# A change to a kernel

A Trainium2 kernel in raw Bass. Each change is traced through the code before it is run; then its result is given, and at the end why.

## The inputs

From the reference program:

~~~python
kernel_name = 'mk_decoder_postln_d2_seqx_r4_6eb10c'
~~~

The reference program's inputs, by name, type and shape:

~~~text
x: float32 [8, 256, 256]
ctx_1024: float32 [8, 256, 256]
fside_BxSxS2_0: float32 [8, 256, 256]
mask_BxS2_bf1: bool [8, 256]
mask_BxSxS2_ik1: int32 [8, 256, 256]
L0_attn_W: float32 [768, 256]
L0_attn_b: float32 [768]
L0_xattn_Wq: float32 [256, 256]
L0_xattn_Wk: float32 [256, 256]
L0_xattn_Wv: float32 [256, 256]
L0_xattn_Wo: float32 [256, 256]
L0_xattn_bo: float32 [256]
L0_xattn_g1: float32 [256]
L0_xattn_b1: float32 [256]
L0_xattn_g2: float32 [256]
L0_xattn_b2: float32 [256]
L0_ffn_n1_w: float32 [256]
L0_ffn_n2_w: float32 [256]
L0_ffn_wq: float32 [256, 256]
L0_ffn_wk: float32 [256, 256]
L0_ffn_wv: float32 [256, 256]
L0_ffn_wo: float32 [256, 256]
L0_ffn_qn_w: float32 [16]
L0_ffn_kn_w: float32 [16]
L0_ffn_gate_w: float32 [4, 256]
L0_ffn_e0_up: float32 [512, 256]
L0_ffn_e0_down: float32 [256, 512]
L0_ffn_e1_w1: float32 [512, 256]
L0_ffn_e1_w2: float32 [512, 256]
L0_ffn_e1_down: float32 [256, 512]
L0_ffn_e2_l1: float32 [512, 256]
L0_ffn_e2_l2: float32 [512, 512]
L0_ffn_e2_l3: float32 [512, 512]
L0_ffn_e2_l4: float32 [256, 512]
L0_ffn_e3_down: float32 [256, 256]
L0_ffn_e3_up: float32 [512, 256]
L0_ffn_e3_out: float32 [256, 512]
L1_attn_ln_w: float32 [256]
L1_attn_ln_b: float32 [256]
L1_attn_Wq: float32 [256, 256]
L1_attn_bq: float32 [256]
L1_attn_Wk: float32 [256, 256]
L1_attn_bk: float32 [256]
L1_attn_Wv: float32 [256, 256]
L1_attn_bv: float32 [256]
L1_attn_Wo: float32 [256, 256]
L1_attn_bo: float32 [256]
L1_xattn_wq_k: float32 [256, 256]
L1_xattn_wq_b: float32 [256]
L1_xattn_wk_k: float32 [256, 256]
L1_xattn_wk_b: float32 [256]
L1_xattn_wv_k: float32 [256, 256]
L1_xattn_wv_b: float32 [256]
L1_xattn_wo_k: float32 [256, 256]
L1_xattn_wo_b: float32 [256]
L1_ffn_wg: float32 [256, 8]
L1_ffn_w1: float32 [8, 256, 1024]
L1_ffn_b1: float32 [8, 1024]
L1_ffn_w2: float32 [8, 1024, 256]
L1_ffn_b2: float32 [8, 256]
~~~

## The kernel

This version passes the check below. Parts that the changes do not touch are left out, as marked.

~~~python
from contextlib import ExitStack
import numpy as np
import concourse.bass as bass
from concourse import mybir
F32 = mybir.dt.float32
F32R = mybir.dt.float32r
BF16 = mybir.dt.bfloat16
I32 = mybir.dt.int32
U32 = mybir.dt.uint32
U8 = mybir.dt.uint8
ALU = mybir.AluOpType
ACT = mybir.ActivationFunctionType
AX = mybir.AxisListType
P = 128
B, S, C = 8, 256, 256
H, D = 16, 16
CC = C // P
TT = S // P
PAIRS = H // 2
LAYERS = 5
STREAMS = 2
HID = 512
E1, DFF, CAP = 8, 1024, int(1.25 * B * S / 8)
KEEP = 192
SKIP = C - KEEP
Q_PARTS = (0, 0, 1)
K_PARTS = (0, 1, 0)
ROWS = D * len(Q_PARTS)
SHIFT = 2
MASK_ROW = ROWS + SHIFT
HALF = P // 2
LOW = -1.0e30
CAUSAL = (0, 2)
SELF_LN = (1, 2, 3)
class Signal:
    def __init__(self, name, sem, known, step=1):
        self.name, self.sem, self.known, self.step, self.count = name, sem, known, step, 0
    def __call__(self, *label):
        key = self.name, self.known["part"], label
        self.count += self.step
        assert self.known["pass"] or not label or key not in self.known, key
        self.known[key] = self.count
        return self.sem, self.step
    def at(self, *label):
        key = self.name, self.known["part"], label
        assert not self.known["pass"] or key in self.known, key
        return self.sem, self.known.get(key, self.step)
def build(nc, t, known):
    known["part"] = "first"
    outer = ExitStack()
    with outer:
        x5_dram = nc.dram_tensor("x5_rows", [B * S, C], F32, kind="Internal").ap()
        slots_dram = nc.dram_tensor("slot_rows", [E1 * CAP, C], F32, kind="Internal").ap()
        expert_dram = nc.dram_tensor("expert_rows", [E1 * CAP, C], F32, kind="Internal").ap()
        with ExitStack() as ctx:
            attention_layers(nc, ctx, t, known, x5_dram)
        known["part"] = "routed"
        with ExitStack() as ctx:
            routed_mixture(nc, ctx, t, known, x5_dram, slots_dram, expert_dram)
START, PARTS, SHIFTED, EXP = -1, PAIRS, PAIRS + 1, PAIRS + 2
OVER = {0: 0, 1: 1, 2: 0, 3: 1, 4: 1}
def schedule():
# ... lines 63 to 80 left out
    def begin(s, places=(0, 0, 0, 0, 2, 0, 1, SHIFTED, SHIFTED)):
        steps = (("ones", s, 0, 0), ("load", s, 0, "ctx"), ("load", s, 0, "x"), ("context", s, 0, 0), ("TC", s, 0, 0), ("T", s, 0, 0),
                 ("q", s, 0, 0), ("k", s, 0, 0), ("split", s, 0, 0))
        at = {}
        for place, step in zip(places, steps):
            at.setdefault(place, []).append(step)
        return at
    def merged(*ats):
        return {place: sum([at.get(place, []) for at in ats], []) for at in ats for place in at}
    def after_experts(s, places):
        steps = [("stat", s, "f", 0), ("norm", s, "f", 0)] + [(x, s, 3, 0) for x in ("T", "q", "k", "again", "split")]
        return {p: [x] for p, x in zip(places, steps)}
# ... lines 93 to 112 left out
    def experts(s, other, names):
        places = PLACES[len(names)]
        for n, (name, e) in enumerate(names):
            yield (name, s, 2, e)
            for k in places[n]:
                yield from other.get(k, ())
    FIRST = [("e2a", 0), ("e3b", 0), ("e2b", 0), ("down", 3), ("e2c", 0), ("e1a", 0), ("down", 2), ("e1b", 0),
             ("down", 1)]
    SECOND = [("e0", 0), ("e2a", 0), ("e3a", 0), ("down", 0), ("e2b", 0), ("e3b", 0), ("e2c", 0), ("down", 3),
              ("e1a", 0), ("down", 2), ("e1b", 0), ("down", 1)]
    PLACES = {9: [[START], [2], [3], [4, 5], [7], [SHIFTED], [], [], []],
# ... lines 124 to 143 left out
def attention_layers(nc, ctx, t, known, x5_dram):
    def sb(name, shape, dt=F32):
        return ctx.enter_context(nc.sbuf_tensor(name, shape, dt))
    work, signals = [], []
    def signal(name, step=1):
        sem = ctx.enter_context(nc.semaphore(name))
        work.append(sem)
        signals.append(Signal(name, sem, known, step))
        return signals[-1]
# ... lines 153 to 161 left out
    sum_cols = sb("sum_cols", [P, 32])
# ... lines 163 to 178 left out
    X = [sb(f"x{s}", [P, TT, C]) for s in range(STREAMS)]
    HB = [sb(f"h{s}", [P, TT, C]) for s in range(STREAMS)]
    HT = [sb(f"hT{s}", [P, CC, S]) for s in range(STREAMS)]
    T = [sb(f"t{s}", [P, TT, C]) for s in range(STREAMS)]
    QK = [sb(f"qk{s}", [P, 2, CC, S]) for s in range(STREAMS)]
    SP = sb("split", [P, 4, CC * S], F32R)
    QKS = [sb(f"stack{s}", [P, H // 2, 2, S], F32R) for s in range(STREAMS)]
    V = [sb(f"v{s}", [P, TT, H, 32]) for s in range(STREAMS)]
    GP = [sb(f"gp{s}", [P, TT, S]) for s in range(STREAMS)]
    NQ = [sb(f"nq{s}", [P, TT, S], BF16) for s in range(STREAMS)]
    NK = [sb(f"nk{s}", [P, TT, S], BF16) for s in range(STREAMS)]
    PR = sb("probs", [P, 5, 2, TT, S])
    HIDDEN = [PR[:, k, :, :, :].rearrange("p a b c -> p (a b) c") for k in range(5)]
    mr_u8 = [sb(f"mr_u8{s}", [1, S], U8) for s in range(STREAMS)]
    m_row = [sb(f"m_row{s}", [1, S], F32R) for s in range(STREAMS)]
    ST = [sb(f"st{s}", [P, TT, 6]) for s in range(STREAMS)]
    MV = [sb(f"mv{s}", [P, TT, 2]) for s in range(STREAMS)]
    VE = [sb(f"ve{s}", [P, 2, TT]) for s in range(STREAMS)]
    RSTD = [sb(f"rstd{s}", [P, 2, TT]) for s in range(STREAMS)]
    MX = [sb(f"mx{s}", [P, TT, 2, PAIRS]) for s in range(STREAMS)]
    MB = [sb(f"max_parts{s}", [P, TT, 2, SHIFT, H // 2]) for s in range(STREAMS)]
    MT = [sb(f"mT{s}", [SHIFT * H, S], F32R) for s in range(STREAMS)]
    RS = [sb(f"rs{s}", [P, TT, H]) for s in range(STREAMS)]
    NT = [HB[s][0:2 * H, 0, :] for s in range(STREAMS)]
    GT = [sb(f"gt{s}", [P, 10, TT, 4]) for s in range(STREAMS)]
    GM = [sb(f"gmx{s}", [P, 6, TT]) for s in range(STREAMS)]
    SLOT = [ctx.enter_context(nc.psum_tensor(f"slot{i}", [P, TT, S], F32)) for i in range(4)]
    BANK = [ctx.enter_context(nc.psum_tensor(f"bank{i}", [P, 2, S], F32)) for i in range(4)]
    bank_filled = signal("bank_filled")
    slot_filled = signal("slot_filled")
    mixed = signal("mixed")
    act_read = signal("act_read")
    dve_read = signal("dve_read")
    exped = signal("exped")
    maxed = signal("maxed")
    dve_step = signal("dve_step")
    act_step = signal("act_step")
    pool_step = signal("pool_step")
# ... lines 217 to 226 left out
    consts_in = ctx.enter_context(nc.semaphore("consts_in"))
    weights_in = [ctx.enter_context(nc.semaphore(f"weights_in{l}")) for l in range(LAYERS + 1)]
    arrived = ctx.enter_context(nc.semaphore("arrived"))
    rounds_ended = ctx.enter_context(nc.semaphore("rounds_ended"))
    released = ctx.enter_context(nc.semaphore("released"))
    COL = {n: i for i, n in enumerate(
        ["g1", "b1", "g2", "b2", "n1", "n2", "lw", "lb", "bqA", "bkA", "bqD", "bkD", "bqE", "bkE", "qn"])}
    GAIN = {1: ("g1", "b1"), 2: ("n1", None), 3: ("lw", "lb"), "f": ("n2", None)}
    QB = {0: "bqA", 3: "bqD", 4: "bqE"}
    KB = {0: "bkA", 3: "bkD", 4: "bkE"}
    def col(name, c=0):
        i = 2 * COL[name] + c
        return cols[:, i:i + 1]
    VROW = {0: 0, 3: 2, 4: 4}
    OROW = {1: 1, 3: 3, 4: 5}
# ... lines 242 to 249 left out
    CONSTS = [(ident, "ident"), (rope_swap, "rope_swap"), (head_sum, "head_sum"), (head_spread, "head_spread"), (rope_cos, "rope_cos"),
              (rope_sin, "rope_sin"), (cols, "cols"), (rows, "rows"), (gate, "gate"), (prefer, "prefer")]
    EXPERTS = [(up0, "up0"), (l1, "l1"), (l2, "l2"), (downs, "downs"), (down3, "down3"), (l3, "l3"), (up3, "up3"),
               (up1a, "up1a"), (up1b, "up1b")]
    with nc.Block() as block:
        @block.sync
        def _(sp):
            sp.dma_start(X[0][:, 0, 0:P], t["causal_q"]).then_inc(consts_in, 16)
            sp.dma_start(X[0][:, 1, 0:P], t["causal_k"]).then_inc(consts_in, 16)
            for dst, name in CONSTS:
                sp.dma_start(dst.ap(), t[name]).then_inc(consts_in, 16)
            sp.dma_start(proj[:, 0:3, :, :], t["proj"][:, 0:3, :, :]).then_inc(weights_in[0], 16)
            sp.wait_ge(consts_in, 16 * (len(CONSTS) + 2))
        @block.gpsimd
        def _(pool):
            pool.memset(neg_half[:, :, :], -0.5)
            pool.memset(eps_col[:, :], eps_f)
            pool.memset(sum_cols[:, 0:D], 0.0)
            pool.memset(sum_cols[:, D:32], 1.0)
        @block.vector
        def _(dve):
            for s in range(STREAMS):
                dve.memset(QKS[s][:, :, 0, :].bitcast(F32), 1.0)
                for a in range(2):
                    dve.memset(QKS[s][HALF * a + 32:HALF * a + HALF, :, 1, :].bitcast(F32), 1.0)
            dve.wait_ge(consts_in, 16 * (len(CONSTS) + 2))
            dve.tensor_copy(ident_b[:, :], ident[:, :])
            dve.tensor_copy(causal_q[:, :], X[0][:, 0, 0:P])
            dve.tensor_copy(causal_k[:, :], X[0][:, 1, 0:P])
            for name in ("bqA", "bqD", "bqE", "qn"):
                at = cols[:, 2 * COL[name]:2 * COL[name] + (1 if name == "qn" else 2)]
                dve.tensor_scalar(at, at, 0.25, None, ALU.mult)
    block = ctx.enter_context(nc.Block())
    ROUNDS = B // STREAMS
    FIRST, ROUND = schedule()
    def start(part):
        known["part"] = part
        for s in signals:
            s.count = 0
    def finish(eng, parts):
        eng.drain()
        eng.sem_inc(arrived, 1)
        eng.wait_ge(released, parts)
    def shift_transfer(s, a):
        return (QKS[s][HALF * a + ROWS:HALF * a + ROWS + SHIFT, :, 0, :].bitcast(F32),
                MT[s][a * SHIFT * PAIRS:(a + 1) * SHIFT * PAIRS, :].bitcast(F32))
    def carried(s, l):
        return (s, l) == (0, 0)
    def bank_of(*label):
        return BANK[known.get(("bank", known["part"], label), 0)]
    def slot_of(*label):
        return SLOT[known.get(("slot", known["part"], label), 0)]
    def mixing(s, l, p):
        return mixed.at(s, l, p) if p % 2 == 0 else bank_filled.at("o", s, l, p // 2)
    READER = {"T": act_read, "TC": act_read, "q": act_read, "k": act_read, "neg": act_read, "sums": act_read, "q2": dve_read, "k2": dve_read, "o": act_read,
              "y": dve_read, "yT": act_read, "w": dve_read, "gate": dve_read, "e0": act_read, "e1a": act_read,
              "e1b": dve_read, "e2a": act_read, "e2b": act_read, "e2c": act_read, "e3a": act_read, "e3b": act_read,
              "down": dve_read}
    def reader(label):
        kind, s, l = label[:3]
        if kind == "v":
            return dve_read if l in VROW else act_read
        return READER[kind]
    @block.tensor
    def _(pe):
        last_in_bank = [None] * 4
        last_in_slot = [None] * len(SLOT)
        turns = {"bank": 0, "slot": 0}
        def bank(*label):
            at = turns["bank"] % 4
            turns["bank"] += 1
            if last_in_bank[at] is not None:
                pe.wait_ge(*reader(last_in_bank[at]).at(*last_in_bank[at]))
            last_in_bank[at] = label
            known["bank", known["part"], label] = at
            return BANK[at]
        def slot(phase, *label):
            k = turns["slot"] % len(SLOT)
            turns["slot"] += 1
            if last_in_slot[k] is not None:
                was, lab = last_in_slot[k]
                pe.wait_ge(*(maxed if was == "max" else exped).at(*lab))
            last_in_slot[k] = (phase, label)
            known["slot", known["part"], (phase, *label)] = k
            return SLOT[k]
        def transposes(label, src):
            ps = bank(*label)
            for c in range(CC):
                for tt in range(TT):
                    mm = pe.transpose(ps[:, c, tt * P:(tt + 1) * P], src[:, tt, c * P:(c + 1) * P], ident[:, :])
            mm.then_inc(*bank_filled(*label))
        def turn(s, l):
            if l == 0:
                pe.wait_ge(*x_in[s].at())
                transposes(("T", s, l), X[s])
                return
            pe.wait_ge(*dve_step.at("h", s, l))
            transposes(("T", s, l), X[s] if l == 4 else HB[s])
        def turn_context(s):
            pe.wait_ge(*dve_step.at("hc", s))
            transposes(("TC", s, 0), HB[s])
        def source(s, l):
            if l == 1:
                if s == 1:
                    pe.wait_ge(*act_read.at("TC", s, 0))
                return GP[s]
            if l == 4:
                pe.wait_ge(*ctx_in[s].at(4))
                return T[s]
            return HT[s]
        def project(kind, s, l, w, src):
            ps = bank(kind, s, l)
            for co in range(CC):
                for ci in range(CC):
                    mm = pe.matmul(ps[:, co, :], proj[:, w, ci, co * P:(co + 1) * P], src[:, ci, :],
                                   start=ci == 0, stop=ci == CC - 1)
            mm.then_inc(*bank_filled(kind, s, l))
        def project_rows(kind, s, l, w, src):
            ps = bank(kind, s, l)
            for tt in range(TT):
                for ci in range(CC):
                    mm = pe.matmul(ps[:, tt, :], src[:, ci, tt * P:(tt + 1) * P], proj[:, w, ci, :],
                                   start=ci == 0, stop=ci == CC - 1)
            mm.then_inc(*bank_filled(kind, s, l))
        def rotary_partners(s, l):
            for n, kind in enumerate(("q", "k")):
                pe.wait_ge(*act_read.at(kind, s, l))
                ps = bank(kind + "2", s, l)
                pe.matmul(ps[:, :, :], rope_swap[:, :], QK[s][:, n, :, :], start=True, stop=True)\
                    .then_inc(*bank_filled(kind + "2", s, l))
        def head_sums(s):
            ps = bank("sums", s, 2)
            pe.wait_ge(*act_step.at("sqk", s))
            for n in range(2):
                for c in range(CC):
                    mm = pe.matmul(ps[0:2 * H, 0, :], head_sum[:, n * CC + c, :], (HB, T)[n][s][:, c, :],
                                   start=n + c == 0, stop=n * CC + c == 2 * CC - 1)
            mm.then_inc(*bank_filled("sums", s, 2))
        def spread_inverses(s):
            pe.wait_ge(*dve_step.at("inverse", s))
            for n, kind in enumerate(("q", "k")):
                ps = bank(kind + "2", s, 2)
                for c in range(CC):
                    mm = pe.matmul(ps[:, c, :], head_spread[:, n * CC + c, :], NT[s], start=True, stop=True)
                mm.then_inc(*bank_filled(kind + "2", s, 2))
# ... lines 395 to 421 left out
        def turn_maxima(s, l):
            ps = bank("neg", s, l)
            pe.wait_ge(*dve_step.at("parts", s, l))
            for qt in range(TT):
                mm = pe.transpose(ps[0:SHIFT * H, 0, qt * P:(qt + 1) * P],
                                  MB[s][:, qt, :, :, :].rearrange("p a b c -> p (a b c)"), ident[:, :])
            mm.then_inc(*bank_filled("neg", s, l))
# ... lines 429 to 439 left out
                                  start=kt == 0, stop=False, skip_group_check=True)
            elif l == 4:
                for a in range(2):
                    pe.matmul(ps[a][:, :, :], ident_b[:, :], NK[s][:, :, :], start=True, stop=False)
            for kt in range(TT):
                q0 = kt * P if l in CAUSAL else 0
                for a, h in enumerate(heads):
                    mm = pe.matmul(ps[a][:, kt, q0:S], keys(s, h, rows)[:, kt * P:(kt + 1) * P],
                                   queries(s, h, rows)[:, q0:S], start=l in (1, 3), stop=l in (1, 3) or kt == TT - 1,
                                   skip_group_check=l in CAUSAL)
                    if kt == TT - 1:
                        mm.then_inc(*slot_filled("exp", s, l, h))
        def mix_values(s, l, p):
            if p == 0:
                pe.wait_ge(*reader(("v", s, l)).at("v", s, l))
            if p % 2 == 0:
                bank("o", s, l, p // 2)
            pe.wait_ge(*exped.at(s, l, 2 * p + 1))
            if l == 4:
                pe.wait_ge(*dve_step.at("weighted", s, p))
                pe.wait_ge(*pool_step.at("weighted", s, p))
            k = p % 3
            for a in range(2):
                h = 2 * p + a
                row = 32 * (h % 4)
                out = bank_of("o", s, l, p // 2)[row:row + 32, 0, :]
                if l == 4:
                    for kt in range(TT):
                        pe.matmul(out, sum_cols[:, :], PR[:, k, a, kt, :], start=kt == 0, stop=False)
                    for kt in range(TT):
                        mm = pe.matmul(out, V[s][:, kt, h, :], PR[:, 3 + p % 2, a, kt, :], start=False,
                                       stop=kt == TT - 1)
                else:
                    for kt in range(TT):
                        q0 = kt * P if l in CAUSAL else 0
                        mm = pe.matmul(out[:, q0:S], V[s][:, kt, h, :], PR[:, k, a, kt, q0:S],
                                       start=kt == 0, stop=kt == TT - 1)
            if p % 2 == 0:
                mm.then_inc(*mixed(s, l, p))
            else:
                mm.then_inc(*bank_filled("o", s, l, p // 2))
        def turn_outputs(s, l, qt):
            if qt == 0:
                pe.wait_ge(*act_read.at("o", s, l, PAIRS // 2 - 1))
            O = QK[s][:, :, :, :].rearrange("p a b c -> p (a b) c")
            ps = bank("y", s, l, qt)
            for g in range(4):
                mm = pe.transpose(ps[:, g // 2, (g % 2) * P:(g % 2 + 1) * P], O[:, g, qt * P:(qt + 1) * P],
                                  ident[:, :])
            mm.then_inc(*bank_filled("y", s, l, qt))
        def expert(kind, s, w, src, kc, halves=2):
            for half in range(halves):
                ps = bank(kind, s, 2, half)
                for j in range(2):
                    o = (2 * half + j) * P
                    for k in range(kc):
                        mm = pe.matmul(ps[:, j, :], w[:, k, o:o + P], src[:, k, :], start=k == 0, stop=k == kc - 1)
                mm.then_inc(*bank_filled(kind, s, 2, half))
        def expert_down(s, e, src):
            ps = bank("down", s, 2, e)
            for tt in range(TT):
                for k in range(4):
                    mm = pe.matmul(ps[:, tt, 0:KEEP], src[:, k, tt * P:(tt + 1) * P], downs[:, e, k, :],
                                   start=k == 0, stop=k == 3)
            mm.then_inc(*bank_filled("down", s, 2, e))
# ... lines 505 to 584 left out
    def _(act):
        free = {k: None for k in range(5)}
        def take(k, reader_is_through):
            if free[k] is not None:
                act.wait_ge(*free[k])
            free[k] = reader_is_through
        def read_turned(kind, s, l, dst, names):
            act.wait_ge(*bank_filled.at(kind, s, l))
            ps = bank_of(kind, s, l)
            if names is None:
                act.activation(dst[:, :, :], ps[:, :, :], ACT.Copy).then_inc(*act_read(kind, s, l))
                return
            gain, bias = names
            for c in range(CC):
                a = act.activation(dst[:, c, :], ps[:, c, :], ACT.Identity, scale=col(gain, c),
                                   bias=col(bias, c) if bias else 0.0)
            a.then_inc(*act_read(kind, s, l))
        def read_projected(kind, s, l):
            n = "qk".index(kind)
            act.wait_ge(*bank_filled.at(kind, s, l))
            if l == 0:
                act.wait_ge(*pool_step.at("nk", s))
            ps = bank_of(kind, s, l)
            scale = 0.25 if kind == "q" and l != 2 else 1.0
            bias = (QB, KB)[n].get(l)
            part = SP[:, 2 * n, :].rearrange("p (c t) -> p c t", c=CC)
            if l == 2:
                act.wait_ge(*pool_step.at("x", s, l))
                act.activation((HB, T)[n][s][:, :, :], ps[:, :, :], ACT.Square).then_inc(*act_step("sq" + kind, s))
            if bias is None:
                if l == 2:
                    scale = col("qn", n)
                else:
                    act.activation(part, ps[:, :, :], ACT.Identity, scale=scale)
                a = act.activation(QK[s][:, n, :, :], ps[:, :, :], ACT.Identity, scale=scale)
            else:
                for c in range(CC):
                    if l != 3:
                        act.activation(part[:, c, :], ps[:, c, :], ACT.Identity, bias=col(bias, c), scale=scale)
                    a = act.activation(QK[s][:, n, c, :], ps[:, c, :], ACT.Identity, bias=col(bias, c), scale=scale)
            a.then_inc(*act_read(kind, s, l))
        def exponentials(s, l, p):
            take(p % 3, mixing(s, l, p))
            for a in range(2):
                h = 2 * p + a
                act.wait_ge(*slot_filled.at("exp", s, l, h))
                ps = slot_of("exp", s, l, h)
                dst = PR[:, p % 3, a, :, :]
                if l in CAUSAL:
                    for kt in range(TT):
                        e = act.activation(dst[:, kt, kt * P:S], ps[:, kt, kt * P:S], ACT.Exp)
                else:
                    e = act.activation(dst, ps[:, :, :], ACT.Exp)
                e.then_inc(*exped(s, l, h))
        def hidden(kind, s, k, func, through, halves=2):
            take(k, through)
            for half in range(halves):
                act.wait_ge(*bank_filled.at(kind, s, 2, half))
                act.activation(HIDDEN[k][:, 2 * half:2 * half + 2, :], bank_of(kind, s, 2, half)[:, :, :], func)\
                   .then_inc(*act_read(kind, s, 2, half))
        def run(steps):
            for k in free:
                free[k] = None
            for step, s, l, n in steps:
# ... lines 649 to 664 left out
                elif step == "shift":
                    act.wait_ge(*bank_filled.at("neg", s, l))
                    act.activation(MT[s][:, :], bank_of("neg", s, l)[0:SHIFT * H, 0, :], ACT.Copy).then_inc(*act_read("neg", s, l))
                    act.wait_ge(*act_read.at("neg", s, l))
                    act.dma_start(*shift_transfer(s, 0)).then_inc(*shift_in[s][0](l))
                elif step == "exp":
                    exponentials(s, l, n)
                elif step == "mix" and n % 2 == 1:
                    act.wait_ge(*bank_filled.at("o", s, l, n // 2))
                    O = QK[s][:, :, :, :].rearrange("p a b c -> p (a b) c")
                    act.activation(O[:, n // 2, :], bank_of("o", s, l, n // 2)[:, 0, :], ACT.Copy).then_inc(*act_read("o", s, l, n // 2))
                elif step == "yT":
                    read_turned("yT", s, l, HT[s], None)
                elif step == "route":
                    act.wait_ge(*dve_step.at("gate_sub", s))
                    act.activation(GT[s][:, 1, :, :], GT[s][:, 0, :, :], ACT.Exp).then_inc(*act_step("gate_exp", s))
                elif step == "e0":
# ... lines 682 to 696 left out
        for l in range(1, LAYERS):
# ... lines 698 to 700 left out
            if l == 2:
                for dst, name in EXPERTS:
                    act.dma_start(dst.ap(), t[name]).then_inc(weights_in[LAYERS], 16)
        finish(act, 1)
        start("round")
# ... lines 706 to 709 left out
    def _(dve):
        def then(ins):
            ins.then_inc(*dve_chain())
            dve.wait_ge(dve_chain.sem, dve_chain.count)
        def later(ins):
            ins.then_inc(*dve_chain())
            return dve_chain.count
        def read(count):
            dve.wait_ge(dve_chain.sem, count)
        def statistics(s, src, label, mean_square):
            for tt in range(TT):
                a = dve.bn_stats(ST[s][:, tt, :], src[:, tt, :])
            then(a)
            for tt in range(TT):
                a = dve.bn_aggr(MV[s][:, tt, :], ST[s][:, tt, :])
            if mean_square:
                then(a)
                then(dve.tensor_tensor(VE[s][:, 0, :], MV[s][:, :, 0], MV[s][:, :, 0], ALU.mult))
                a = dve.tensor_tensor(MV[s][:, :, 1], VE[s][:, 0, :], MV[s][:, :, 1], ALU.add)
            a.then_inc(*dve_step("stat", *label))
        def centred(s, src, dst, which):
            for tt in range(TT):
                a = dve.tensor_scalar(dst[:, tt, :], src[:, tt, :], MV[s][:, tt, 0:1], RSTD[s][:, which, tt:tt + 1],
                                      ALU.subtract, ALU.mult)
            return a
        def normalise(s, l, after):
            dve.wait_ge(*pool_step.at("rstd", s, l))
            if after in SELF_LN:
                centred(s, T[s], HB[s], 1).then_inc(*dve_step("h", s, after))
            else:
                centred(s, T[s], X[s], 0).then_inc(*dve_step("h", s, after))
        def read_values(s, l):
            dve.wait_ge(*bank_filled.at("v", s, l))
            ps = bank_of("v", s, l)
            if l == 4 or s == 1:
                dve.wait_ge(*pool_step.at("v_zeros" if l == 4 else "v_ones", s))
            for tt in range(TT):
                a = dve.tensor_tensor(V[s][:, tt, :, 0:D], ps[:, tt, :].rearrange("p (h d) -> p h d", d=D),
                                      rows[:, VROW[l], :].rearrange("p (h d) -> p h d", d=D), ALU.add)
            a.then_inc(*dve_read("v", s, l))
        def partners(s, l):
            for n, kind in enumerate(("q", "k")):
                dve.wait_ge(*bank_filled.at(kind + "2", s, l))
                dve.wait_ge(*pool_step.at("x", s, l))
                sin = rope_sin[:, :].unsqueeze(1).to_broadcast([P, CC, S])
                dve.tensor_tensor((HB, T)[n][s][:, :, :], bank_of(kind + "2", s, l)[:, :, :], sin, ALU.mult)\
                   .then_inc(*dve_read(kind + "2", s, l))
        def rotate(s, l):
            done = []
            for n, kind in enumerate(("q", "k")):
                dve.wait_ge(*dve_read.at(kind + "2", s, l))
                dve.wait_ge(*pool_step.at("cos" + kind, s, l))
                done.append(later(dve.tensor_tensor(QK[s][:, n, :, :], QK[s][:, n, :, :], (HB, T)[n][s][:, :, :],
                                                    ALU.add)))
            return done
        def normalise_heads(s, l):
            for n, kind in enumerate(("q", "k")):
                dve.wait_ge(*bank_filled.at(kind + "2", s, l))
                dve.wait_ge(*act_read.at(kind, s, l))
                dve.tensor_tensor(QK[s][:, n, :, :], QK[s][:, n, :, :], bank_of(kind + "2", s, l)[:, :, :], ALU.mult)\
                   .then_inc(*dve_read(kind + "2", s, l))
        def split(s, l):
            full = [QK[s][:, n, :, :].rearrange("p a b -> p (a b)") for n in range(2)]
            done = rotate(s, l) if l == 3 else None
            for n, kind in enumerate("qk"):
                if l in (2, 3):
                    if l == 3:
                        read(done[n])
                    else:
                        dve.wait_ge(*dve_read.at(kind + "2", s, l))
                    dve.tensor_copy(SP[:, 2 * n, :], full[n]).then_inc(*dve_step("high " + kind, s, l))
            for n, kind in enumerate("qk"):
                if l in (2, 3):
                    dve.wait_ge(*dve_step.at("high " + kind, s, l))
                else:
                    dve.wait_ge(*act_read.at(kind, s, l))
                a = dve.tensor_tensor(SP[:, 2 * n + 1, :], full[n], SP[:, 2 * n, :], ALU.subtract)
            a.then_inc(*dve_step("split", s, l))
        def maximum(s, l, p):
            for h in (2 * p, 2 * p + 1):
                dve.wait_ge(*slot_filled.at("max", s, l, h))
                ps = slot_of("max", s, l, h)
                if l in CAUSAL:
                    for qt in range(TT):
                        a = dve.tensor_reduce(MX[s][:, qt, h % 2, p:p + 1], ps[:, qt, 0:(qt + 1) * P], AX.X, ALU.max)
                else:
                    a = dve.tensor_reduce(MX[s][:, :, h % 2, p], ps[:, :, :], AX.X, ALU.max)
                a.then_inc(*maxed(s, l, h))
        def maxima_parts(s, l):
            m = MX[s][:, :, :, :].rearrange("p q a h -> p (q a) h")
            high, low = [MB[s][:, :, :, j, :].rearrange("p q a h -> p (q a) h") for j in range(2)]
            dve.wait_ge(*maxed.at(s, l, H - 1))
            then(dve.tensor_scalar(high.bitcast(F32R), m, -1.0, None, ALU.mult))
            dve.scalar_tensor_tensor(out=low.bitcast(F32R), in0=m, scalar=-1.0,
                                     in1=high, op0=ALU.mult, op1=ALU.subtract)\
               .then_inc(*dve_step("parts", s, l))
        def outputs(s, l, qt):
            dve.wait_ge(*bank_filled.at("y", s, l, qt))
            ps = bank_of("y", s, l, qt)[:, :, :].rearrange("p a (b e) -> p (a b) e", e=32)
            then(dve.reciprocal(RS[s][:, qt, :].unsqueeze(2), ps[:, :, D:D + 1]))
            dst = HB[s][:, qt, :].rearrange("p (h d) -> p h d", d=D)
            dve.tensor_tensor(dst, ps[:, :, 0:D], RS[s][:, qt, :].unsqueeze(2).to_broadcast([P, H, D]), ALU.mult)\
               .then_inc(*dve_read("y", s, l, qt))
        def residual(s, l):
# ... lines 814 to 820 left out
            if l == 2:
                dve.wait_ge(*pool_step.at("x", s, 2))
                dve.tensor_copy(T[s][:, :, 0:SKIP], X[s][:, :, 0:SKIP])
                dve.tensor_tensor(T[s][:, :, SKIP:C], ps[:, :, SKIP:C], X[s][:, :, SKIP:C], ALU.add)\
                   .then_inc(*dve_read("w", s, l))
            else:
                dve.wait_ge(*pool_step.at("xb", s, l))
                dve.tensor_tensor(t_, ps[:, :, :], x_, ALU.add).then_inc(*dve_read("w", s, l))
            dve.wait_ge(*dve_read.at("w", s, l))
# ... lines 830 to 855 left out
        def read_gate(s):
            dve.wait_ge(*bank_filled.at("gate", s, 2))
            dve.tensor_scalar(GT[s][:, 2, :, :], bank_of("gate", s, 2)[:, :, 0:4], 3.4028235e38, -3.4028235e38,
                              ALU.min, ALU.max).then_inc(*dve_read("gate", s, 2))
            dve.wait_ge(*dve_read.at("gate", s, 2))
            then(dve.tensor_reduce(GM[s][:, 0, :], GT[s][:, 2, :, :], AX.X, ALU.max))
            dve.tensor_tensor(GT[s][:, 0, :, :], GT[s][:, 2, :, :],
                              GM[s][:, 0, :].unsqueeze(2).to_broadcast([P, TT, 4]), ALU.subtract)\
               .then_inc(*dve_step("gate_sub", s))
        def add_expert(s, e):
            dve.wait_ge(*bank_filled.at("down", s, 2, e))
            ps = bank_of("down", s, 2, e)
            for tt in range(TT):
                acc = T[s][:, tt, SKIP:C]
                a = dve.scalar_tensor_tensor(out=acc, in0=ps[:, tt, 0:KEEP], scalar=GT[s][:, 9, tt, e:e + 1], in1=acc,
                                             op0=ALU.mult, op1=ALU.add)
            a.then_inc(*dve_read("down", s, 2, e))
            dve.wait_ge(*dve_read.at("down", s, 2, e))
        def run(steps):
            for step, s, l, n in steps:
                if step == "context":
                    dve.wait_ge(*ctx_in[s].at(0))
                    statistics(s, HB[s], (s, "c"), False)
                    dve.wait_ge(*pool_step.at("rstd", s, "c"))
                    centred(s, HB[s], HB[s], 0).then_inc(*dve_step("hc", s))
                elif step == "v read" and l in VROW:
                    read_values(s, l)
                elif step == "again" and l == 2:
                    dve.wait_ge(*act_read.at("sums", s, l))
                    dve.reciprocal(NT[s], NT[s]).then_inc(*dve_step("inverse", s))
                elif step == "spread":
                    normalise_heads(s, l)
                elif step == "again" and l == 3:
                    partners(s, l)
                elif step == "split":
                    split(s, l)
                elif step == "max":
                    maximum(s, l, n)
                elif step == "parts":
                    maxima_parts(s, l)
                elif step == "exp" and l == 4:
                    dve.wait_ge(*exped.at(s, l, 2 * n))
                    dve.wait_ge(*group_in[s].at())
                    if n >= 2:
                        dve.wait_ge(*mixing(s, l, n - 2))
                    elif s == 1:
                        dve.wait_ge(*mixing(0, l, PAIRS - 2 + n))
                    dve.tensor_tensor(PR[:, 3 + n % 2, 0, :, :], PR[:, n % 3, 0, :, :], GP[s][:, :, :], ALU.mult)\
                       .then_inc(*dve_step("weighted", s, n))
                elif step == "y":
                    outputs(s, l, n)
                elif step == "w":
                    residual(s, l)
                elif step == "stat":
                    statistics(s, T[s], (s, l), l == 2)
                elif step == "norm" and l == 2:
                    dve.wait_ge(*pool_step.at("rstd", s, 2))
                    for tt in range(TT):
                        a = dve.tensor_scalar(HB[s][:, tt, :], T[s][:, tt, :], RSTD[s][:, 0, tt:tt + 1], None, ALU.mult)
                    a.then_inc(*dve_step("h", s, "f"))
                    dve.wait_ge(*dve_step.at("h", s, "f"))
                    then(dve.tensor_tensor(T[s][:, :, :], T[s][:, :, :], X[s][:, :, :], ALU.add))
                elif step == "norm":
# ... lines 919 to 940 left out
    def _(pool):
        def then(ins):
            ins.then_inc(*pool_chain())
            pool.wait_ge(pool_chain.sem, pool_chain.count)
        def inverse_roots(s, l, eps, again=None):
            pool.wait_ge(*dve_step.at("stat", s, l))
            a = pool.tensor_scalar(VE[s][:, 0, :], MV[s][:, :, 1], eps, None, ALU.add)
            n = 1
            if again is not None:
                a = pool.tensor_scalar(VE[s][:, 1, :], MV[s][:, :, 1], 1.0 + again, eps * again, ALU.mult, ALU.add)
                n = 2
            then(a)
            pool.tensor_tensor(RSTD[s][:, 0:n, :], VE[s][:, 0:n, :], neg_half[:, 0:n, :], ALU.pow)\
                .then_inc(*pool_step("rstd", s, l))
        def centred(s, l, after):
            for tt in range(TT):
                a = pool.tensor_scalar(X[s][:, tt, :], T[s][:, tt, :], MV[s][:, tt, 0:1], RSTD[s][:, 0, tt:tt + 1],
                                       ALU.subtract, ALU.mult)
            a.then_inc(*pool_step("x", s, after))
        def run(steps):
            for step, s, l, n in steps:
                if step == "ones":
                    if known["part"] == "round" and s == 0:
                        pool.wait_ge(*mixing(0, 4, PAIRS - 1))
                    pool.memset(V[s][:, :, :, D:32], 1.0).then_inc(*pool_step("v_ones", s))
                elif step == "context":
                    inverse_roots(s, "c", eps_n)
                    pool.wait_ge(*mask_in[s].at("all"))
                    for dst, src in ((NQ[s], QK[s][:, 0, :, :]), (NK[s], QK[s][:, 1, :, :])):
                        a = pool.tensor_scalar(dst[:, :, :], src.bitcast(I32), 1.0e9, -1.0e9, ALU.mult, ALU.add)
                    a.then_inc(*pool_step("nk", s))
                    pool.tensor_scalar(m_row[s][:, :], mr_u8[s][:, :], -LOW, LOW, ALU.mult, ALU.add)\
                        .then_inc(*pool_step("m_row", s))
                    pool.wait_ge(*pool_step.at("m_row", s))
                elif step == "stat":
                    if l == 2:
                        inverse_roots(s, l, eps_f)
                    else:
                        inverse_roots(s, l, eps_n, {0: eps_n, 1: eps_f, "f": eps_n}.get(l))
                        if l in (0, 1, "f"):
                            pool.wait_ge(*pool_step.at("rstd", s, l))
                            centred(s, l, 3 if l == "f" else l + 1)
                elif step == "q" and l == 4:
                    pool.wait_ge(*mixing(s, 3, PAIRS - 1))
                    pool.memset(V[s][:, :, :, D:32], 0.0).then_inc(*pool_step("v_zeros", s))
                elif step == "again" and l == 3:
                    for k, kind in enumerate(("q", "k")):
                        pool.wait_ge(*bank_filled.at(kind + "2", s, l))
                        qk = QK[s][:, k, :, :]
                        pool.tensor_tensor(qk, qk, rope_cos[:, :].unsqueeze(1).to_broadcast([P, CC, S]), ALU.mult)\
                            .then_inc(*pool_step("cos" + kind, s, l))
                elif step == "exp" and l == 4:
                    pool.wait_ge(*exped.at(s, l, 2 * n + 1))
                    pool.wait_ge(*group_in[s].at())
                    if n >= 2:
                        pool.wait_ge(*mixing(s, l, n - 2))
                    elif s == 1:
                        pool.wait_ge(*mixing(0, l, PAIRS - 2 + n))
                    pool.tensor_tensor(PR[:, 3 + n % 2, 1, :, :], PR[:, n % 3, 1, :, :], GP[s][:, :, :], ALU.mult)\
                        .then_inc(*pool_step("weighted", s, n))
                elif step == "split" and l in OROW:
                    pool.wait_ge(*(dve_step.at("h", s, l) if l == 4 else pool_step.at("x", s, l)))
                    pool.wait_ge(*bank_filled.at("T", s, l))
                    x_ = X[s][:, :, :]
                    if l == 3:
                        then(pool.tensor_tensor(x_, x_, x_, ALU.add))
                    b_ = rows[:, OROW[l], :].unsqueeze(1).to_broadcast([P, TT, C])
                    pool.tensor_tensor(x_, x_, b_, ALU.add).then_inc(*pool_step("xb", s, l))
        start("first")
        run(FIRST)
        finish(pool, 1)
        start("round")
        with pool.Fori(0, ROUNDS) as i:
            run(ROUND)
            finish(pool, i + 2)
    @block.sync
    def _(sp):
        flat = "b p t c -> (b p) t c"
        def stack(s, l):
            for j, (a, b) in enumerate(zip(Q_PARTS, K_PARTS)):
                if j == 0 and l in (2, 3):
                    sp.wait_ge(*dve_step.at("high k", s, l))
                elif j == 0:
                    sp.wait_ge(*act_read.at("k", s, l))
                    sp.wait_ge(*act_read.at("q", s, l))
                elif j == 1:
                    sp.wait_ge(*dve_step.at("split", s, l))
                for c in range(CC):
                    sp.dma_start(QKS[s][HALF * c + D * j:HALF * c + D * (j + 1), :, :, :].bitcast(F32),
# ... lines 1030 to 1051 left out
        def run(steps, batch):
            for step, s, l, n in steps:
# ... lines 1054 to 1064 left out
                elif step == "norm" and l == 3:
                    sp.wait_ge(*dve_step.at("h", s, 4))
                    sp.dma_start(T[s][:, :, :], t["ctxT"][at].rearrange(flat)).then_inc(*ctx_in[s](4))
                elif step == "out":
                    sp.wait_ge(*dve_step.at("h", s, LAYERS))
                    rows_out = x5_dram.rearrange("(b t p) c -> b p t c", t=TT, p=P)[at]
                    sp.dma_start(rows_out.rearrange(flat), X[s][:, :, :]).then_inc(*x_out[s]())
        def clear():
            for sem in work:
                sp.sem_clear(sem)
            sp.sem_inc(released, 1)
# ... lines 1076 to 1090 left out
def routed_mixture(nc, ctx, t, known, x5_dram, slots_dram, expert_dram):
    def sb(name, shape, dt=F32):
        return ctx.enter_context(nc.sbuf_tensor(name, shape, dt))
    def signal(name, step=1):
        return Signal(name, ctx.enter_context(nc.semaphore(name)), known, step)
    G = B * S // P
    SLOTS = E1 * CAP
    ST = SLOTS // P
    CH = [(0, P), (P, P), (2 * P, CAP - 2 * P)]
    FC = DFF // P
# ... lines 1101 to 1136 left out
    BANK = [ctx.enter_context(nc.psum_tensor(f"pbank{i}", [P, 512], F32)) for i in range(8)]
# ... lines 1138 to 1168 left out
    UPS = [BANK[k] for k in range(2, 5)]
    DOWNS = [BANK[k] for k in range(5, 8)]
    @block.sync
    def _(sp):
# ... lines 1173 to 1175 left out
        for dst, name in ((ident, "ident"), (upto, "upto"), (wg, "wg"), (prefer, "prefer8"), (b1, "b1"), (b2, "b2")):
            sp.dma_start(dst.ap(), t[name]).then_inc(*const_in(name))
        def weights(e):
            for name, dst in (("w1", w1), ("w2", w2)):
                if e >= 1:
                    sp.wait_ge(*dve_low.at(name, e - 1))
                sp.dma_start(dst[:, :, :], t[name][e]).then_inc(*w_in[name](e))
# ... lines 1183 to 1200 left out
    TURN = [BANK[k] for k in (0, 1, 5, 6)]
    def logits(pe, n):
        pe.wait_ge(*turned_by(n).at(n))
        for k in range(2):
            g = 2 * n + k
            for ci in range(CC):
                mm = pe.matmul(BANK[2][:, g * E1:(g + 1) * E1], xt[:, n % 4, ci, k * P:(k + 1) * P], wg[:, ci, :],
                               start=ci == 0, stop=ci == CC - 1)
        mm.then_inc(*pe_logits(n))
    def turned_by(n):
        return (act_turned, dve_turned)[n % 2]
# ... lines 1212 to 1241 left out
        def products(out, left, right, start, stop):
            pe.matmul(out, left[0], right[1], start=start, stop=False)
            pe.matmul(out, left[1], right[0], start=False, stop=False)
            return pe.matmul(out, left[0], right[0], start=False, stop=stop)
# ... lines 1246 to 1284 left out
        def weights_high(name, e):
            high, full = {"w1": (w1_high, w1), "w2": (w2_high, w2)}[name]
            act.wait_ge(*w_in[name].at(e))
            if e >= 1:
                act.wait_ge(*(pe_up.at(e - 1, FC - 1) if name == "w1" else pe_down.at(e - 1, 2)))
            act.activation(high[:, :, :], full[:, :, :], ACT.Copy).then_inc(*act_high(name, e))
# ... lines 1291 to 1311 left out
    def _(dve):
        def then(ins):
            ins.then_inc(*dve_chain())
            dve.wait_ge(dve_chain.sem, dve_chain.count)
        def wide(k):
            return red[:, k, :].unsqueeze(2).to_broadcast([P, G, E1])
        L = lambda k: lg[:, k, :, :]
        R = lambda k: red[:, k, :]
# ... lines 1320 to 1362 left out
        def weights_low(name, e):
            low, high, full = {"w1": (w1_low, w1_high, w1), "w2": (w2_low, w2_high, w2)}[name]
            dve.wait_ge(*act_high.at(name, e))
            dve.tensor_tensor(low[:, :, :], full[:, :, :], high[:, :, :], ALU.subtract).then_inc(*dve_low(name, e))
# ... lines 1367 to 1388 left out
        def normalised(k):
            dve.wait_ge(*pool_done.at("rstd", k))
            for g in range(4 * k, 4 * k + 4):
                a = dve.tensor_scalar(back[:, g, :], x5[:, g, :], mv[:, g, 0:1], rstd[:, g:g + 1], ALU.subtract,
                                      ALU.mult)
            a.then_inc(*dve_out(k))
# ... lines 1395 to 1499 left out
def program(nc, arrays, known):
    t = {}
    for name, v in arrays.items():
        t[name] = nc.dram_tensor(f"in_{name}", v.shape, mybir.dt.from_np(v.dtype), kind="ExternalInput").ap()
    t["out"] = nc.dram_tensor("out_x", [B * S, C], F32, kind="ExternalOutput").ap()
    for name in ("x", "ctx", "ctxT"):
        t[name] = t[name].rearrange("b (t p) c -> b p t c", p=P)
    build(nc, t, known)
    return nc
def kernel(**inputs):
    import concourse.bacc as bacc
    from concourse.bass_utils import run_bass_kernel_spmd
    arrays = layouts(inputs)
    known = {"pass": False}
    program(bacc.Bacc("TRN2", target_bir_lowering=False, num_devices=1), arrays, known)
    known["pass"] = True
    nc = program(bacc.Bacc("TRN2", target_bir_lowering=False, num_devices=1), arrays, known)
    r = run_bass_kernel_spmd(nc, [{f"in_{k}": v for k, v in arrays.items()}], core_ids=[0])
    return r.results[0]["out_x"].reshape(B, S, C)
~~~

## The check

Each version is built for the chip and then run in the instruction-level simulator with its race detector on. The run must end, and the outputs must be finite and agree with the reference within bounds. A version can fail by a data race, a semaphore race, a deadlock, NaN or inf, wrong values, a read of memory that it has not written, or a refusal by the build. The simulator fills memory that was never written with NaN and refuses most reads of bytes that still belong to an earlier tile. The race detector takes semaphore waits and drains, with what follows from them, as order. Queue order serves between TensorE's matmuls and transposes, except in the row-tile case below; on another engine it does not order a compute instruction's write after an earlier compute instruction's read, whatever the distance. It also counts as data races, when nothing orders them, two engines on one PSUM bank and 32-partition quadrant, reads included; two matmuls from different row tiles of one tiling mode into one bank and quadrant; and two Pool instructions in which different Q7 cores both read or both write the same 16 partitions, the cores being counted from each operand's start partition. A wait on an engine's compute instruction covers its earlier compute instructions. Most reads of SBUF or PSUM bytes last written under another tensor's name are refused, padding included.

## Change 1, to the kernel above

~~~diff
--- before.py
+++ after.py
@@ -300,7 +300,7 @@
     def slot_of(*label):
         return SLOT[known.get(("slot", known["part"], label), 0)]
     def mixing(s, l, p):
-        return mixed.at(s, l, p) if p % 2 == 0 else bank_filled.at("o", s, l, p // 2)
+        return mixed.at(s, l, p) if l == 4 and p % 2 == 0 else bank_filled.at("o", s, l, p // 2)
     READER = {"T": act_read, "TC": act_read, "q": act_read, "k": act_read, "neg": act_read, "sums": act_read, "q2": dve_read, "k2": dve_read, "o": act_read,
               "y": dve_read, "yT": act_read, "w": dve_read, "gate": dve_read, "e0": act_read, "e1a": act_read,
               "e1b": dve_read, "e2a": act_read, "e2b": act_read, "e2c": act_read, "e3a": act_read, "e3b": act_read,
@@ -452,28 +452,35 @@
         def mix_values(s, l, p):
             if p == 0:
                 pe.wait_ge(*reader(("v", s, l)).at("v", s, l))
+            if l == 4:
+                mix_weighted(s, l, p)
+            elif p % 2 == 1:
+                mix_four(s, l, p // 2)
+        def mix_four(s, l, g):
+            bank("o", s, l, g)
+            pe.wait_ge(*exped.at(s, l, 4 * g + 3))
+            for kt in range(TT):
+                q0 = kt * P if l in CAUSAL else 0
+                for j in range(4):
+                    out = bank_of("o", s, l, g)[32 * j:32 * j + 32, 0, q0:S]
+                    mm = pe.matmul(out, V[s][:, kt, 4 * g + j, :], PR[:, (2 * g + j // 2) % 4, j % 2, kt, q0:S],
+                                   start=kt == 0, stop=kt == TT - 1)
+            mm.then_inc(*bank_filled("o", s, l, g))
+        def mix_weighted(s, l, p):
             if p % 2 == 0:
                 bank("o", s, l, p // 2)
             pe.wait_ge(*exped.at(s, l, 2 * p + 1))
-            if l == 4:
-                pe.wait_ge(*dve_step.at("weighted", s, p))
-                pe.wait_ge(*pool_step.at("weighted", s, p))
-            k = p % 3
-            for a in range(2):
-                h = 2 * p + a
-                row = 32 * (h % 4)
-                out = bank_of("o", s, l, p // 2)[row:row + 32, 0, :]
-                if l == 4:
-                    for kt in range(TT):
-                        pe.matmul(out, sum_cols[:, :], PR[:, k, a, kt, :], start=kt == 0, stop=False)
-                    for kt in range(TT):
-                        mm = pe.matmul(out, V[s][:, kt, h, :], PR[:, 3 + p % 2, a, kt, :], start=False,
-                                       stop=kt == TT - 1)
-                else:
-                    for kt in range(TT):
-                        q0 = kt * P if l in CAUSAL else 0
-                        mm = pe.matmul(out[:, q0:S], V[s][:, kt, h, :], PR[:, k, a, kt, q0:S],
-                                       start=kt == 0, stop=kt == TT - 1)
+            out = [bank_of("o", s, l, p // 2)[32 * (2 * (p % 2) + a):32 * (2 * (p % 2) + a) + 32, 0, :]
+                   for a in range(2)]
+            for kt in range(TT):
+                for a in range(2):
+                    pe.matmul(out[a], sum_cols[:, :], PR[:, p % 3, a, kt, :], start=kt == 0, stop=False)
+            pe.wait_ge(*dve_step.at("weighted", s, p))
+            pe.wait_ge(*pool_step.at("weighted", s, p))
+            for kt in range(TT):
+                for a in range(2):
+                    mm = pe.matmul(out[a], V[s][:, kt, 2 * p + a, :], PR[:, 3 + p % 2, a, kt, :], start=False,
+                                   stop=kt == TT - 1)
             if p % 2 == 0:
                 mm.then_inc(*mixed(s, l, p))
             else:
@@ -900,6 +907,8 @@
                         dve.wait_ge(*mixing(s, l, n - 2))
                     elif s == 1:
                         dve.wait_ge(*mixing(0, l, PAIRS - 2 + n))
+                    else:
+                        dve.wait_ge(*mixing(1, 3, PAIRS - 1))
                     dve.tensor_tensor(PR[:, 3 + n % 2, 0, :, :], PR[:, n % 3, 0, :, :], GP[s][:, :, :], ALU.mult)\
                        .then_inc(*dve_step("weighted", s, n))
                 elif step == "y":
@@ -996,6 +1005,8 @@
                         pool.wait_ge(*mixing(s, l, n - 2))
                     elif s == 1:
                         pool.wait_ge(*mixing(0, l, PAIRS - 2 + n))
+                    else:
+                        pool.wait_ge(*mixing(1, 3, PAIRS - 1))
                     pool.tensor_tensor(PR[:, 3 + n % 2, 1, :, :], PR[:, n % 3, 1, :, :], GP[s][:, :, :], ALU.mult)\
                         .then_inc(*pool_step("weighted", s, n))
                 elif step == "split" and l in OROW:
~~~

### Trace

**Step 1. The hunks in order.**
- `mixing`: for l ≠ 4 every pair now maps to `bank_filled.at("o", s, l, p // 2)`. For l = 4 even pairs keep `mixed`.
- `mix_values`: l ≠ 4 runs `mix_four` on odd p only. It touches one BANK, V, and PR slot `(2 * g + j // 2) % 4`, and it increments `bank_filled`.
- `mix_weighted`: for l = 4 it works in kt-major order. The waits on `weighted` now stand between the `sum_cols` matmuls and the V matmuls.
- DVE `exp`, l = 4: stream 0, n < 2 gains a wait on `mixing(1, 3, PAIRS - 1)`.
- Pool `exp`, l = 4: the same new wait.

**Step 2. Does anything still wait on a `mixed` label that is no longer incremented?** For l ≠ 4, `mixed(s, l, p)` is never issued. The printed waits go through `mixing`: `take(p % 3, mixing(s, l, p))`, Pool's `mixing(s, 3, PAIRS - 1)`, and the ones at l = 4. With p = 0 at l = 0, `mixing` gives `bank_filled.at("o", 0, 0, 0)`, which `mix_four` increments at g = 0. The left-out lines may hold more users, and they are not guessed at. In the printed code the labels match.

**Step 3. PSUM side of `mix_four`.** For g = 0 the outputs are partitions 0:32, 32:64, 64:96 and 96:128 of one bank, columns q0:S, and V gives M = 32. Each output is its own quadrant. K is 128 partitions, so there is one row tile. For kt = 0 the four matmuls use start=True, and for kt = 1 start=False. The Trainium skill's PSUM page says the bits are cleared per bank and written quadrant, so j = 1 with start=True does not clear the bits of j = 0. In causal layers kt = 0 covers 0:256 and kt = 1 covers 128:256, which adds onto set bits. The accumulation is sound. `bank(...)` runs first and waits for the bank's previous reader.

**Step 4. Slots: who writes the bytes that `mix_four` reads?** The reader is `PR[:, (2 * g + j // 2) % 4, j % 2, kt, q0:S]`. The pair is p = 2g + j // 2, so the slot is p % 4. The writer is `exponentials`, which no hunk touches: `take(p % 3, mixing(s, l, p))` and `dst = PR[:, p % 3, a, :, :]`.

| pair | written slot | read slot |
|---|---|---|
| 0 | 0 | 0 |
| 1 | 1 | 1 |
| 2 | 2 | 2 |
| 3 | 0 | 3 |
| 4 | 1 | 0 |
| 5 | 2 | 1 |
| 6 | 0 | 2 |
| 7 | 1 | 3 |

The two agree for p = 0, 1 and 2 only. From pair 3 onward the reader looks at other bytes.

**Step 5. Does the wait order at least let g = 1 be reached?** ACT at p = 3 calls `take(0, ...)` and waits for `mixing(0, 0, 0)`, which is `bank_filled` of g = 0. PE at g = 0 waits for `exped.at(s, l, 3)`, written at p = 1. So g = 0 does not need p = 3. At p = 4 ACT waits for g = 0 again, and at p = 5 (slot 2) for `mixing(0, 0, 2)`, which is g = 1. PE at g = 1 waits for `exped.at(s, l, 7)`, which is p = 3. No cycle appears in these waits. The exact interleaving of the score steps stands in `schedule`, which is left out. A gap of two pairs suffices, so g = 1 is reached unless that order is unusual.

**Step 6. What is in PR slot 3 when stream 0, layer 0, g = 1 reads it?** For j = 2, 3 the index is (2 + 1) % 4 = 3. The printed writers of slot 3 are:
- `HIDDEN[3]` through `hidden(...)`, which belongs to the experts of layer 2;
- the `weighted` products `PR[:, 3 + n % 2, ...]`, which belong to l = 4.

In the prelude Pool and DVE write `neg_half`, `eps_col`, `sum_cols`, QKS, `ident_b`, the causal tensors and `cols`, none of them PR, and its DMAs do not write PR either. Layers 2 and 4 come after layer 0 of stream 0, since that stream's later layers depend on it, and stream 1 starts no earlier. So PE reads `PR[:, 3, 0, 0, 0:256]` as the moving operand before anything has written it. The simulator fills such bytes with NaN, and the read is of unwritten memory. This holds on every schedule.

**Step 7. Later consequences on the same layer.** At g = 2 PE reads slots 0 and 1. ACT at p = 6 writes slot 0 after waiting `mixing(s, l, 3)`, which is g = 1 only. So ACT's write of slot 0 at p = 6 is not ordered with PE's read of slot 0 at g = 2, a data race. It stands after the g = 1 read. Slot 3 is read by `mix_four` with no entry in `free[3]`. The values would also be wrong for pair 4, which reads slot 0 while its own exponentials lie in slot 1. All of these come after step 6.

**Step 8. The l = 4 path.** For p = 0 the `sum_cols` matmuls read `PR[:, 0, a, ...]` after `exped` 1, and `exped` 1 follows `exped` 0 on ACT. The V matmuls read slot 3 after both `weighted` waits. start=True is set at kt = 0 for each a, with a in its own quadrant (rows 0 and 32; for p = 1 rows 64 and 96). `mixed` or `bank_filled` sits on the last matmul, and PE matmuls complete in order. This path agrees with the writer's `p % 3`.

**Step 9. The new else waits.** Stream 0 with n = 0 or 1 writes slot 3 or 4, and waits for `bank_filled` "o", (1, 3, 3). They guard slot 3 against stream 1's l = 3 read at pair 7, which fits a four-slot reader. A hang would need stream 1's l = 3 mix, or work that it depends on, to stand behind the new waits. That order is in `schedule`, left out, and it is later than step 6 in any case.

**Step 10. Weighing.** The writer rotates over three slots and the reader over four. The first mismatch is pair 3 of the first attention layer, where slot 3 has no writer yet. It is met in the first group of pairs after g = 0, before the race of step 7 and before any output. The forecast is a read of never-written memory. The same bytes could be reported as NaN, and the unordered slot reuse as a data race, but the unwritten read is first and is certain.

Verdict before the run: it reads memory that it has not written, or goes out of bounds (chance of passing: 2 in 100).

### Result

The version read memory that it had not written, or went out of bounds.

~~~text
RuntimeError: Attempt to read data for sbuf tensor probs (id: 53) accessed memory that's uninitialized
~~~

## Trying a fix

Steps 4 and 6 found this fault: the message's `probs` (id 53) is `PR`, whose slot 3 `mix_four` reads at g = 1 while `exponentials` still writes pair 3 into slot 0. The writer and its `take` must use four slots outside layer 4.

~~~diff
--- before.py
+++ after.py
@@ -632,10 +632,11 @@
             a.then_inc(*act_read(kind, s, l))
         def exponentials(s, l, p):
-            take(p % 3, mixing(s, l, p))
+            k = p % 3 if l == 4 else p % 4
+            take(k, mixing(s, l, p))
             for a in range(2):
                 h = 2 * p + a
                 act.wait_ge(*slot_filled.at("exp", s, l, h))
                 ps = slot_of("exp", s, l, h)
-                dst = PR[:, p % 3, a, :, :]
+                dst = PR[:, k, a, :, :]
                 if l in CAUSAL:
                     for kt in range(TT):
~~~

Pair p now lands where `mix_four` reads it. Pairs 4 and 5 wait for group 0 and pairs 6 and 7 for group 1, which also removes the race of step 7. Layer 4 keeps three slots and the added waits guard slot 3. The left-out schedule and the left-out DVE expert lines are the risk: an unguarded write of `HIDDEN[3]` or a blocked group could show next, but the pair distances make both unlikely. Chance of passing: 85 in 100.

The patched version passed the check.

The run confirms that the version passes once writer, `take` and reader use the same slot; it does not test the index and the wait apart, and the patched version was not run on a chip. The patch cures the fault and adds no order beyond the reuse waits of four slots. It gives up no part of the change. That the left-out DVE expert lines and `schedule` were harmless was a guess, which the pass fits. No other printed place needs mending. The "must" of the try is too strong: by the printed lines, a reader on `p % 3` outside layer 4 would agree with the unpatched writer and its `take` too (not run).

## Why change 1 failed

The deciding rule, that a read of never-written memory is refused, comes from the check and the message. The tensor name does not give the slot. By the printed code it is slot 3: pairs 0 to 2 had filled slots 0 to 2, and slot 3 is the only slot that the patch adds to those `exponentials` writes, after which the refusal was gone. In the passing kernel, writer and reader both used p % 3, and `take` kept the reuse wait under that same index.

On a chip the results would be wrong: it would multiply V by stale bytes for pair 3, and pair 4 would read slot 0 while its own values lie in slot 1 (not run).

The trace in hindsight. The forecast was right. Steps 4 and 6 decided it and hold, but the "stream 1 starts no earlier" and "on every schedule" of step 6 rest on the left-out `schedule`; the result fits them. Step 5 also leans on that order, and the result is consistent with g = 1 being reached. The race of step 7 recounts correctly, but no run reached it. The patched version lacks it, since p = 6 then takes slot 2, after g = 1, and g = 2 reads slots 0 and 1.

To carry over. When a change alters the slot index at a producer or a consumer of a rotating buffer, tabulate the written and read slot for each item, past the wrap of both indices, for every producer and consumer, touched by the diff or not. Then check that each write into a slot is ordered after the last read of what the slot held.
